# A change to a kernel

A Trainium2 kernel in raw Bass. Each change is traced through the code before it is run; then its result is given, and at the end why.

## The inputs

The reference program's inputs, by name, type and shape:

~~~text
x: float32 [6250, 256]
src: int32 [100000]
dst: int32 [100000]
edge_weight: float32 [100000]
L0_mix_Wqkv: float32 [768, 256]
L0_mix_bqkv: float32 [768]
L0_mix_Wproj: float32 [256, 256]
L0_mix_bproj: float32 [256]
L0_mix_temperature: float32 [1, 8, 1, 1]
L0_ffn_gate_w: float32 [256, 16]
L0_ffn_gate_b: float32 [16]
L0_ffn_w1: float32 [16, 256, 512]
L0_ffn_b1: float32 [16, 512]
L0_ffn_w2: float32 [16, 512, 256]
L0_ffn_b2: float32 [16, 256]
L0_ffn_gamma: float32 [256]
L0_ffn_beta: float32 [256]
~~~

## The kernel

This version passes the check below. Parts that the changes do not touch are left out, as marked.

~~~python
from contextlib import ExitStack
import concourse.bass as bass
from concourse import mybir
ALU = mybir.AluOpType
ACT = mybir.ActivationFunctionType
AX = mybir.AxisListType
F32 = mybir.dt.float32
I32 = mybir.dt.int32
BF16 = mybir.dt.bfloat16
U32 = mybir.dt.uint32
P = 128
N = 6250
E = 100000
C = 256
H, D = 8, 32
X = 16
F = 512
FC = F // P
NT = 50
NP = NT * P
EB = 8
GB = 12
NBK = 49
CT = 16
NCH = 49
ET = NCH * CT
assert ET * P >= E and NBK * P >= N
NB = 112
NRB = NB * EB // 64
assert NB * EB * P >= E + NBK * (2 * P - 1) and NRB * 64 == NB * EB
DUMMY = 1024 * P
CW = CT * P + P
WID = NBK * CT
TG = 112
NTG = WID // TG
assert TG * NTG == WID and TG % CT == 0
BEND = [7, 14, 21, 28, 35, 42, 47, 49]
OHA = 6
CAP = (ET + 4) * P
LW = DUMMY + NBK * CAP
BIG = 16384
DW = 48
NK = NBK
QB = 4
NQB = (NK + QB - 1) // QB
SKIP = 6
KE = 4
# ... lines 48 to 54 stand in the diff
U = 5
NU = NT // U
R = NP + P
ZW = C + 4
FT = 116
FTL = FT + 4
assert FT >= (2 * NP + X * (P - 1)) // P
ZR = X * R + 20 * P
def width(b):
    return min(QB, NK - QB * b)
def batch_of(c):
    return sum(c >= end for end in BEND)
def first_edge(z):
    if z >= 2 * NQB:
        return EP
    if z >= 2 * (NQB - 1):
        left = EP - KP - 2 * PER * (NQB - 1)
        return EP - left + (z % 2) * (left // 2)
    return KP + PER * z
def pair_order():
    order = [("edge", e) for e in range(KP)]
    for z in range(2 * NQB):
        mine = [("edge", e) for e in range(first_edge(z), first_edge(z + 1))]
        if z and z % 2 == 0:
            mine.insert(0, ("proj", QB * (z // 2 - 1)))
            mine.insert(2, ("proj", QB * (z // 2 - 1) + 2))
        order += mine
    order.append(("proj", NK - 1))
    return {what: i for i, what in enumerate(order)}
ORDER = pair_order()
PAIRS = len(ORDER)
def program(nc, x, srcT, dstT, wT, wqkvT, bqkv, wprojT, bproj, temp, gate_w, gate_b, w1, b1T, w2, b2,
            gamma, beta, out):
    with ExitStack() as ctx:
        def sb(name, shape, dt=F32):
            return ctx.enter_context(nc.sbuf_tensor(name, shape, dt))
        def sem(name):
            return ctx.enter_context(nc.semaphore(name))
        def sems(name, n):
# ... lines 94 to 101 left out
        bkt_dram = nc.dram_tensor("bkt_dram", [NRB, 64], I32).ap()
# ... lines 103 to 131 left out
        big = sb("big", [P, 2 * X * 1024])
        used = [0]
        def part(shape, dt=F32):
            n = 1
            for k in shape[1:]:
                n *= k
            a = big[:, used[0]:used[0] + n]
            used[0] += n
            if dt != F32:
                a = a.bitcast(dt)
            if len(shape) == 3:
                a = a.rearrange("p (a b) -> p a b", a=shape[1])
            if len(shape) == 4:
                a = a.rearrange("p (a b c) -> p a b c", a=shape[1], b=shape[2])
            return a
# ... lines 147 to 157 left out
        assert 15 * P <= 3 * NB * EB
        dstA = part([P, NB * EB], I32)
        locA = part([P, NB * EB])
        wA = part([P, NB * EB])
        iotaP = part([P, P])
        either = used[0]
        wqkv = part([P, 2, 3 * C])
        bqkv_b = part([P, 2 * C])
        scratch0 = used[0]
        qkvb = part([P, 2 * C])
        sq = part([P, 2 * C])
        ss = part([P, 2 * H])
        nrm = part([P, 2 * H])
        rn = part([P, 2 * H])
        kd = [part([P, H, DW]) for _ in range(2)]
        KX = 1 + 2 * P
        kx = [part([P, 2, KX]) for _ in range(2)]
        vb = [part([P, C]) for _ in range(2)]
        kk0 = part([P, H, 16, D])
        over = used[0]
        used[0] = either
        fin = [part([P, 512]) for _ in range(2)]
        ling = [part([P, 386]) for _ in range(2)]
        selT = part([P, 4, P])
        m2T = [part([P, 4, P]) for _ in range(2)]
        m16 = [part([P, P]) for _ in range(2)]
        linT = [part([P, P]) for _ in range(2)]
        gram = [part([P, P]) for _ in range(2)]
        gvec = [part([P, 1]) for _ in range(2)]
        cvec = [part([P, 1]) for _ in range(2)]
        qfree = used[0]
        used[0] = either
        dterm = part([P, 512])
        rden = part([P, 512])
        qT = [part([P, 512]) for _ in range(2)]
        assert used[0] <= either + 2308
        used[0] = qfree
        sqq = [part([P, 512]) for _ in range(2)]
        assert used[0] <= over - 4096
# ... lines 197 to 203 stand in the diff
        rows = big[:, ROW0:].rearrange("p (t c) -> p t c", t=NK)
        used[0] = late0
        rg = [part([P, P]) for _ in range(NRB)]
        assert used[0] <= ROW0
        win = [unsorted[:, P * k:P * (k + 1)] for k in range(14)]
        tailz = unsorted[:, 14 * P:15 * P]
        used[0] = scratch0
        wE = part([P, ET])
        bktB = part([P, ET // 2], BF16)
        packed = part([P, ET])
        iotaB = part([P, WID // 2], BF16).rearrange("p (b t) -> p b t", t=CT)
        Bm = [part([P, WID // 2], BF16).rearrange("p (b t) -> p b t", t=CT) for _ in range(2)]
        tri = part([P, WID // 2], BF16)
        bsel = part([P, NTG * NBK], BF16).rearrange("p (g m) -> p g m", g=NTG)
        onesB = part([P, P // 2], BF16)
        rankB = part([P, P // 2], BF16)
        ttS = [part([P, 4], BF16) for _ in range(2)]
        fold4 = part([P, 32])
        rawI = part([P, CT], I32)
        pkI = part([P, 2, CT], I32)
        pkF = [part([P, 2, CT]) for _ in range(2)]
        iotaC = part([P, CT])
        hit = part([P, CT, CT])
        lw = [part([P, CT, 2, CT]) for _ in range(2)]
        ohs0 = part([P, CT * P])
        ohs = [ohs0.rearrange("p (t s) -> p t s", t=CT), None]
        perm4 = [part([P, P]) for _ in range(2)]
        permC = [part([P, P]) for _ in range(2)]
        ntab = [part([P, 7, 2 * NBK]) for _ in range(2)]
        tab0 = used[0]
        cupI = part([P, 7, NBK], I32)
        ncolI = part([P, 7, NBK], I32)
        cend = part([P, 7, NBK])
        cbeg = part([P, 7, NBK])
        usel = part([P, 7, NBK])
        vsel = part([P, 7, NBK])
        msel = part([P, 7, NBK])
        reset = part([P, 7, NBK])
        brun = part([P, 8, NBK])
# ... lines 243 to 263 left out
        colj = part([P, NRB])
        rowj = part([P, NRB])
        row13 = part([P, NRB])
        bk13 = part([P, NRB])
        rpk = part([P, 2, 64], I32)
        assert used[0] <= ROW0, used[0]
        bk13I = sb("bk13I", [P, NRB], I32)
        idxr = sb("idxr", [P, NRB], I32)
# ... lines 272 to 274 left out
        sel13, sel13b = [ohs0[:, 1024 * m:1024 * m + NRB * NBK].rearrange("p (g b) -> p g b", g=NRB) for m in range(2)]
# ... lines 276 to 280 left out
        assert used[0] <= ROW0
# ... lines 282 to 300 left out
        tileB = late[0:1, 0:NB * EB].bitcast(I32)
# ... lines 302 to 349 left out
        ps_zT = [b6[:, 0:C], b7[:, 0:C]]
        ps_lg = [bank[0][:, 0:U * X], bank[3][:, 0:U * X]]
        ps_rk = bank[1][:, 0:U * X]
        ps_cnt = bank[2][:, 0:X]
        ps_hT = [bank[2], bank[3]]
        ps_y2 = [bqk[:, 0:C], bqk[:, 512:512 + C]]
        s_const = sem("s_const")
        s_cload = sem("s_cload")
        s_zz = sem("s_zz")
        s_rz = sem("s_rz")
        s_bp = sem("s_bp")
        s_bpe = sem("s_bpe")
        s_accb = sem("s_accb")
        s_B = sem("s_B")
        s_tt = sem("s_tt")
        s_ttS = sem("s_ttS")
        s_rank = sem("s_rank")
        s_tot = sem("s_tot")
        s_totS = sem("s_totS")
        s_pos = sem("s_pos")
        s_pk = sem("s_pk")
        s_oha0 = sem("s_oha0")
        s_oha = sem("s_oha")
        s_lw = sem("s_lw")
        s_perm = sem("s_perm")
        s_perm4 = sem("s_perm4")
        s_fold = sem("s_fold")
        s_foldS = sem("s_foldS")
        s_sort = sems("s_sort", 2)
        s_idxs = sem("s_idxs")
        s_win = sems("s_win", 7)
        s_scat = sem("s_scat")
        s_tailm = sem("s_tailm")
        s_idxt = sem("s_idxt")
        s_idxr = sem("s_idxr")
        s_rg = sems("s_rg", NRB // 2)
        s_rect = sem("s_rect")
        s_recs = sem("s_recs")
        s_bkt = sem("s_bkt")
# ... lines 389 to 394 stand in the diff
        s_act = sem("s_act")
        s_ask = sem("s_ask")
        s_xin = sems("s_xin", 2)
        s_xn = sem("s_xn")
        s_xnst = sem("s_xnst")
        s_d = sem("s_d")
        s_pair = sem("s_pair")
        s_gath = sems("s_gath", GB // 2)
        s_xTp = sem("s_xTp")
        s_xT = sem("s_xT")
        s_qkv = sem("s_qkv")
        s_bias = sem("s_bias")
        s_sq = sem("s_sq")
        s_kk = sem("s_kk")
        s_acc = sem("s_acc")
        s_mom = sem("s_mom")
        s_vb = sem("s_vb")
        s_qr = sem("s_qr")
        s_kx = sem("s_kx")
        s_kd = sem("s_kd")
        s_fin = sem("s_fin")
        s_finT = sem("s_finT")
        s_m2T = sem("s_m2T")
        s_corr = sem("s_corr")
        s_qT = sem("s_qT")
        s_qTc = sem("s_qTc")
        s_sel = sem("s_sel")
        s_feat = sem("s_feat")
        s_ym = sem("s_ym")
        s_R = sem("s_R")
        s_t = sem("s_t")
        s_den = sem("s_den")
        s_denr = sem("s_denr")
        s_o = sem("s_o")
        s_w = sem("s_w")
        s_gst = sem("s_gst")
        s_grt = sem("s_grt")
        s_gsc = sem("s_gsc")
        s_df = sem("s_df")
# ... lines 434 to 475 left out
        for what, i in ORDER:
# ... lines 477 to 479 left out
        def _(sp):
# ... lines 481 to 532 left out
            sp.dma_start(z_dram[X * R:, :].rearrange("(r p) c -> p r c", p=P),
                         padrow.unsqueeze(1).broadcast_to([P, 20, ZW])).then_inc(s_pz, 16)
# ... lines 535 to 579 left out
        def _(pool):
# ... lines 581 to 598 left out
            done(pool.iota(iotaP, [[1, P]], base=0, channel_multiplier=0, allow_small_or_imprecise_dtypes=True))
            done(pool.iota(iotaBf, [[1, NBK], [0, CT]], base=0, channel_multiplier=0, allow_small_or_imprecise_dtypes=True))
            done(pool.iota(pidx, [[0, 1]], base=0, channel_multiplier=1, allow_small_or_imprecise_dtypes=True))
            done(pool.iota(colj, [[64, NRB]], base=0, channel_multiplier=1, allow_small_or_imprecise_dtypes=True))
# ... lines 603 to 616 left out
            assert n[0] == NCONST
# ... lines 618 to 622 left out
            for m, end in enumerate(BEND):
# ... lines 624 to 632 left out
                if m == 0:
                    pool.wait_ge(s_bpe, 1)
                    pool.wait_ge(s_xn, NU)
                    for u in range(NU):
                        mine = acc[:, u * U:(u + 1) * U, :]
                        pool.tensor_tensor(mine, mine, bprojE.unsqueeze(1).broadcast_to([P, U, C]), ALU.add).then_inc(s_accb, 1)
# ... lines 639 to 655 left out
            for g in range(NRB):
# ... lines 657 to 659 left out
            pool.wait_ge(s_recs, NRB)
            pool.wait_ge(s_bktst, 16)
            pool.wait_ge(s_xnst, 16 * NU)
            for t in range(2 * EP):
                if t >= GB:
                    pool.wait_ge(s_pair, ORDER["edge", (t - GB) // 2] + 1)
# ... lines 666 to 688 left out
            for t in range(FT):
# ... lines 690 to 695 left out
                if 4 <= t < 4 + NT:
                    mine = acc[:, t - 4, :]
                    pool.tensor_tensor(mine, mine, beta_b[:], ALU.add).then_inc(s_xb, 1)
            pool.wait_ge(s_gb, 32)
            for u in range(NU):
                pool.wait_ge(s_fn, u + 1)
                pool.tensor_tensor(zc[u], zc[u], gamma_b.unsqueeze(1).broadcast_to([P, U, C]), ALU.mult).then_inc(s_gm, 1)
        @block.scalar
        def _(act):
# ... lines 705 to 720 left out
            def unit_root(u, q):
                answer(q, std5[:], mv[:, ds(u * U, U), 1:2].rearrange("p u o -> p (u o)"), ACT.Sqrt, bias=eps[:])
            def norm_rows(u):
                act.wait_ge(s_ask, 2 * u + 2)
                for j in range(min(U, NK - u * U)):
                    t = u * U + j
                    row = rows[:, ds(t, 1), :].rearrange("p o c -> p (o c)")
                    a = act.activation(row, acc[:, ds(t, 1), :].rearrange("p o c -> p (o c)"), ACT.Identity, scale=rstd[:, ds(t, 1)], bias=nbias[:, ds(t, 1)])
# ... lines 729 to 737 left out
                m = batch_of(c)
                act.wait_ge(s_tot, c + 1)
                if m >= 2:
                    act.wait_ge(s_idxs, m - 1)
                act.activation(ntab[m % 2][:, c - (BEND[m - 1] if m else 0), :], ps_tot, ACT.Copy).then_inc(s_totS, 1)
            def sort_perm(c):
                act.wait_ge(s_perm, c + 1)
                if c >= 2:
                    act.wait_ge(s_fold, c - 1)
                act.activation(perm4[c % 2], ps_perm, ACT.Copy).then_inc(s_perm4, 1)
            def sort_fold(c):
                act.wait_ge(s_fold, c + 1)
                if c >= 2:
                    act.wait_ge(s_sort[c % 2], 16 * (c // 2))
                act.activation(permC[c % 2][0:32, :], ps_fold, ACT.Copy).then_inc(s_foldS, 1)
            def sort_slots(c):
                act.wait_ge(s_pk, c + 1)
                if c >= 2:
                    act.wait_ge(s_perm, c - 1)
                for t in range(OHA):
                    act.activation(ohs[c % 2][:, t, :], iotaP, ACT.Square, scale=-1.0, bias=pkF[c % 2][:, 1, t:t + 1]
                                   ).then_inc(s_oha0, 1)
                act.wait_ge(s_oha0, OHA * (c + 1))
                mine = ohs[c % 2][:, 0:OHA, :]
                act.activation(mine, mine, ACT.Relu, scale=-1.0, bias=ones[:, 0:1]).then_inc(s_oha, 1)
            sort_totals(0)
            sort_table(0)
            for c in range(NCH):
                if c:
                    sort_perm(c - 1)
                if c < NCH - 1:
                    sort_totals(c + 1)
                sort_slots(c)
                if c < NCH - 1:
                    sort_table(c + 1)
                if c:
                    sort_fold(c - 1)
                if c < NU:
                    unit_root(c, 2 * c)
                if 0 < c <= NU:
# ... lines 778 to 788 stand in the diff
                act.activation(vb[k], bqk[:, 2 * C:3 * C], ACT.Copy).then_inc(s_vb, 1)
                act.activation(sq, qkvb, ACT.Square).then_inc(s_sq, 1)
# ... lines 791 to 802 stand in the diff
                act.wait_ge(s_qT, z + 1)
                if z >= 2:
                    act.wait_ge(s_ym, 16 * (z - 1))
                    act.wait_ge(s_t, z - 1)
                act.activation(qT[z % 2][:, 0:n], ps_X[:, 0:n], ACT.Copy)
# ... lines 808 to 814 stand in the diff
                        if m >= 8:
                            act.wait_ge(s_ym, m - 7)
# ... lines 817 to 822 stand in the diff
            def gate_root(u):
                act.wait_ge(s_gst, u + 1)
                act.activation(std5[:], mv[:, u * U:(u + 1) * U, 1:2].rearrange("p u o -> p (u o)"), ACT.Sqrt, bias=eps[:]
                               ).then_inc(s_grt, 1)
            def gate_z(u):
                k = u % 2
                act.wait_ge(s_gsc, u + 1)
                if u >= 2:
                    act.wait_ge(s_zst[k], 16 * (u // 2))
                for j in range(U):
                    t = u * U + j
                    if u >= 2:
                        act.wait_ge(s_zsc[k][j], 32 * (u // 2))
                    act.activation(zt5[k][:, j, 0:C], acc[:, t, :], ACT.Identity, scale=rstd[:, t:t + 1], bias=nbias[:, t:t + 1]
                                   ).then_inc(s_z, 1)
            def gate_exp(u):
                act.wait_ge(s_df, u + 1)
                act.activation(ew[:], df[:], ACT.Exp).then_inc(s_ew, 1)
            def gate_turn(u):
                for j in range(U):
                    g = (U * (u % 2) + j) % 2
                    act.wait_ge(s_zTp, u * U + j + 1)
                    act.activation(zT[g], ps_zT[g].rearrange("p (c n) -> p c n", c=2), ACT.Copy).then_inc(s_zT, 1)
            for u in range(NU):
                gate_root(u)
                if u:
                    gate_exp(u - 1)
                gate_z(u)
                gate_turn(u)
            gate_exp(NU - 1)
            act.wait_ge(s_dz, 4)
            act.wait_ge(s_tab, 1)
            with act.Fori(X // 2, X) as e:
                row = act.value_load(tailI[0:1, ds(e, 1)], min_val=0, max_val=X * R - P)
                act.dma_start(z_dram[ds(row, P), :], padrow).then_inc(s_tail, 16)
            def evac_zT(t, k):
                act.wait_ge(f_zT, t + 1)
                act.activation(zT[k % 2], ps_zT[k % 2].rearrange("p (c n) -> p c n", c=2), ACT.Copy).then_inc(f_zTe, 1)
            def weigh(t, k):
                act.wait_ge(f_yo, t + 3)
                act.wait_ge(f_meta, t + 1)
                act.activation(yo[k], yo[k], ACT.Copy, scale=wslot[k][:]).then_inc(f_ys, 1)
            def expert(t, k):
                ex = act.value_load(expI[0:1, ds(t, 1)], min_val=0, max_val=X - 1)
                act.wait_ge(f_hT, t + 1)
                for c in range(FC):
                    a = act.activation(hT[k % 2][:, c, :], ps_hT[k % 2][:, c * P:(c + 1) * P], ACT.Relu,
                                       bias=b1c[:, ds(ex * FC + c, 1)])
# ... lines 871 to 884 left out
            def combine_root(u):
                act.wait_ge(s_cst, u + 1)
                act.activation(std5[:], mv[:, u * U:(u + 1) * U, 1:2].rearrange("p u o -> p (u o)"), ACT.Sqrt, bias=eps[:]
                               ).then_inc(s_crt, 1)
            def combine_rows(u):
                act.wait_ge(s_csc, u + 1)
                for j in range(U):
                    t = u * U + j
                    a = act.activation(zc[u][:, j, :], zc[u][:, j, :], ACT.Identity, scale=rstd[:, t:t + 1], bias=nbias[:, t:t + 1])
# ... lines 894 to 898 left out
        def _(v):
# ... lines 900 to 912 left out
            def loop(first, last, body):
                start = base[0] + n[0]
                per = body_steps[body]
                with v.Fori(first, last) as i:
                    base[0], n[0] = start + (i - first) * per, 0
                    body(i, False)
                    assert n[0] == per, n[0]
# ... lines 920 to 953 left out
            def count(c):
# ... lines 955 to 957 left out
                v.tensor_tensor(Bm[k], bktB[:, c * CT:(c + 1) * CT].unsqueeze(1).broadcast_to([P, NBK, CT]), iotaB,
                                ALU.is_equal).then_inc(s_B, 1)
# ... lines 960 to 1014 left out
            def sort_chunk(c):
# ... lines 1016 to 1031 left out
                at = mark(v.tensor_tensor(hit, iotaC.unsqueeze(1).broadcast_to([P, CT, CT]),
                                          pkF[k][:, 0, :].unsqueeze(2).broadcast_to([P, CT, CT]), ALU.is_equal))
                mark(v.tensor_tensor(ohs[k][:, OHA:CT, :], iotaP.unsqueeze(1).broadcast_to([P, CT - OHA, P]),
                                     pkF[k][:, 1, OHA:CT].unsqueeze(2).broadcast_to([P, CT - OHA, P]), ALU.is_equal))
                need(at)
                mark(v.tensor_tensor(lw[k][:, :, 0, :], hit, packed[:, sl].unsqueeze(2).broadcast_to([P, CT, CT]), ALU.mult))
                mark(v.tensor_tensor(lw[k][:, :, 1, :], hit, wE[:, sl].unsqueeze(2).broadcast_to([P, CT, CT]), ALU.mult))
# ... lines 1039 to 1045 left out
            def sort_setup():
# ... lines 1047 to 1062 left out
                mark(v.tensor_scalar(bsel[:, :, 0:NBK], bselI, p16, None, ALU.is_equal))
                mark(v.tensor_scalar(bsel[:, :, NBK:2 * NBK], bselI, p16, None, ALU.is_gt))
                mark(v.tensor_scalar(fold4, iotaP[:, 0:32], pm32, None, ALU.is_equal))
# ... lines 1066 to 1068 left out
                mark(v.tensor_scalar(brun[:, 0, :], iotaP[:, 0:NBK], float(CAP), float(DUMMY), ALU.mult, ALU.add))
                mark(v.tensor_scalar(bbase, iotaP[:, 0:NBK], float(CAP), float(DUMMY), ALU.mult, ALU.add))
# ... lines 1071 to 1073 left out
                mark(v.tensor_scalar(gbase, iotaP[:, 0:7], float(2 * CW), None, ALU.mult))
                mark(v.scalar_tensor_tensor(out=colj, in0=hi64.broadcast_to([P, NRB]), scalar=-64.0, in1=colj, op0=ALU.mult, op1=ALU.add))
                mark(v.tensor_scalar(wrapF, selR, float(D), -float(D), ALU.is_ge, ALU.mult))
                mark(v.tensor_scalar(selI, selI, pm32, None, ALU.is_equal))
# ... lines 1078 to 1081 left out
                mark(v.scalar_tensor_tensor(out=gbase, in0=hi64.broadcast_to([P, 7]), scalar=float(CW), in1=gbase, op0=ALU.mult, op1=ALU.add))
                mark(v.tensor_scalar(tailw, colp, float(NBK), float(P), ALU.is_ge, ALU.mult))
                mark(v.scalar_tensor_tensor(out=rowj, in0=hi64.broadcast_to([P, NRB]), scalar=float(LW // P), in1=colj, op0=ALU.mult, op1=ALU.add))
# ... lines 1085 to 1088 left out
                mark(v.tensor_scalar(wrapF, wrapF, pm32, None, ALU.is_equal))
                v.wait_ge(s_bp, 1)
                v.tensor_tensor(bprojE, bproj_b, ps_bp, ALU.add).then_inc(s_bpe, 1)
                join()
                mark(v.tensor_tensor(tailw, tailw, wordo, ALU.add))
                mark(v.tensor_tensor(sel.rearrange("p g f -> p (g f)"), wrapF.rearrange("p s i -> p (s i)"),
                                     selI.rearrange("p s i -> p (s i)"), ALU.add))
                join()
            def sort_finish():
                last = brun[:, BEND[-1] - BEND[-2], :]
                mark(v.scalar_tensor_tensor(out=jsel, in0=iotaP[:, 0:NBK], scalar=colp, in1=last, op0=ALU.is_equal, op1=ALU.mult, accum_out=off))
                link(v.tensor_tensor(fsel, last, bbase, ALU.subtract))
                link(v.tensor_tensor(idxt[:, 0:1], off, tailw, ALU.add))
                v.tensor_scalar(idxt[:, 1:2], idxt[:, 0:1], float(P), None, ALU.add).then_inc(s_idxt, 1)
                link(v.tensor_scalar(fcupI, fsel, 255.0, None, ALU.add))
                link(v.tensor_scalar(fncolI, fcupI, 8, None, ALU.arith_shift_right))
                link(v.tensor_scalar(fncolI, fncolI, 1, None, ALU.arith_shift_left))
                link(v.tensor_tensor_scan(fend, ones[:, 0:NBK], fncolI, 0.0, ALU.mult, ALU.add))
                link(v.tensor_tensor(fbeg, fend, fncolI, ALU.subtract))
                mark(v.scalar_tensor_tensor(out=fsel, in0=bbase, scalar=1.0 / P, in1=fbeg, op0=ALU.mult, op1=ALU.subtract))
                join()
                mark(v.tensor_scalar(fsel, fsel, -128.0, None, ALU.add))
                wide = [P, NRB, NBK]
                v.wait_ge(s_perm, NCH)
                mark(v.tensor_tensor(sel13, fend.unsqueeze(1).broadcast_to(wide), colj.unsqueeze(2).broadcast_to(wide), ALU.is_gt))
                mark(v.tensor_tensor(sel13b, fbeg.unsqueeze(1).broadcast_to(wide), colj.unsqueeze(2).broadcast_to(wide), ALU.is_gt))
                join()
                mark(v.tensor_reduce(bk13, sel13, AX.X, ALU.add))
                link(v.tensor_tensor(sel13b, sel13, sel13b, ALU.subtract))
                link(v.tensor_tensor(sel13b, sel13b, fsel.unsqueeze(1).broadcast_to(wide), ALU.mult))
                link(v.tensor_reduce(row13, sel13b, AX.X, ALU.add))
                v.tensor_tensor(idxr[:], row13, rowj, ALU.add).then_inc(s_idxr, 1)
                v.tensor_scalar(bk13I[:], bk13, -1.0, float(NBK), ALU.mult, ALU.add).then_inc(s_bkt, 1)
            def unpack():
                for g in range(NRB):
                    cols = slice(64 * g, 64 * (g + 1))
                    v.wait_ge(s_rect, g + 1)
                    mark(v.tensor_copy(wA[:, cols], ps_rec[g % 2][:, 64:P]))
                    link(v.tensor_copy(rpk[:, 0, :], ps_rec[g % 2][:, 0:64]))
                    mark(v.tensor_scalar(dstA[:, cols], rpk[:, 0, :], 7, None, ALU.arith_shift_right))
                    link(v.tensor_scalar(rpk[:, 1, :], rpk[:, 0, :], 127, None, ALU.bitwise_and))
# ... lines 1130 to 1142 stand in the diff
                mine = flat(acc[:, ds(bk, 1), :])
                v.wait_ge(s_pair, p + 1)
                v.wait_ge(s_add, ADDS[p])
                v.tensor_tensor(mine, mine, ps_pair[p % 2][:, 0:C], ALU.add).then_inc(s_add, 1)
            def collect_proj(i):
                p = ORDER["proj", i]
                v.wait_ge(s_pair, p + 1)
# ... lines 1150 to 1161 stand in the diff
                                       window(kd[k], h * DW + 1, [[1, 16], [1, D]]), ALU.mult)
            def key_turn(s):
                k = s % 2
                e = KE * (s - SKIP)
                def edges(a, b):
                    if s >= SKIP:
                        for i in range(a, b):
                            edge(e + i)
                v.wait_ge(s_qkv, s + 1)
                if s:
                    v.wait_ge(s_kk, s)
# ... lines 1173 to 1179 stand in the diff
                v.sem_inc(s_ask, 1)
                if s >= SKIP:
                    collect_edge(2 * e)
                v.wait_ge(s_act, NU + s + 1)
                link(v.tensor_scalar(nrm, nrm, EPS_N, None, ALU.max))
                link(v.reciprocal(rn, nrm))
                link(v.tensor_tensor(rn, rn, fac, ALU.mult))
                if s == NK - 1:
                    link(v.tensor_scalar(rn[:, H:2 * H], rn[:, H:2 * H], vmask, None, ALU.mult))
                qh = qkvb[:, 0:C].rearrange("p (h d) -> p h d", h=H)
                kh = qkvb[:, C:2 * C].rearrange("p (h d) -> p h d", h=H)
                rq = rn[:, 0:H].unsqueeze(2)
                rk_ = rn[:, H:2 * H].unsqueeze(2)
                if s >= 2:
                    v.wait_ge(s_acc, s - 1)
                    v.wait_ge(s_kx, s - 1)
                mark(v.tensor_tensor(kd[k][:, :, 0:D], kh, rk_.broadcast_to([P, H, D]), ALU.mult))
                mark(v.tensor_tensor(kd[k][:, :, D:DW], kh[:, :, 0:16], rk_.broadcast_to([P, H, 16]), ALU.mult))
                if s == 0:
                    v.wait_ge(s_xnst, 16 * NU)
                v.tensor_tensor(qrow(s).rearrange("p (h d) -> p h d", h=H), qh, rq.broadcast_to([P, H, D]), ALU.mult
                                ).then_inc(s_qr, 1)
                join()
                v.sem_inc(s_kd, 1)
                for h in range(3):
                    shifted(k, h)
                edges(1, 2)
                for h in range(3, 6):
                    shifted(k, h)
                edges(2, 3)
                shifted(k, 6)
                shifted(k, 7).then_inc(s_kk, 1)
                edges(3, KE)
            def finish_moments():
                v.wait_ge(s_acc, NK)
                for a in range(2):
                    mark(v.tensor_scalar(fin[a], bank[a][:], 0.5, None, ALU.mult))
                    mark(v.tensor_copy(ling[a], bank[2 + a][:, 0:386]))
                join()
# ... lines 1219 to 1246 left out
            def query_half(z):
                b, a = z // 2, z % 2
                n = P * width(b)
                mine = [e for what, e in ORDER if what == "edge" and first_edge(z) <= e < first_edge(z + 1)]
                go = iter(mine)
                def next_edge():
                    e = next(go, None)
                    if e is not None:
                        edge(e)
# ... lines 1256 to 1276 left out
                for e in go:
                    edge(e)
# ... lines 1279 to 1291 left out
            def gate_back(u):
                k = u % 2
                v.wait_ge(s_lg, u + 1)
                link(v.tensor_tensor(lg[:], ps_lg[k].rearrange("p (u e) -> p u e", u=U),
                                     gb_b[:].unsqueeze(1).broadcast_to([P, U, X]), ALU.add))
# ... lines 1297 to 1306 left out
                for m in range(2):
                    mark(v.tensor_tensor(oh[m], iota16[:].unsqueeze(1).broadcast_to([P, U, X]),
                                         idf[:, :, m:m + 1].broadcast_to([P, U, X]), ALU.is_equal))
# ... lines 1310 to 1323 left out
                link(v.tensor_scalar(wsum[:], ew[:], 1.0, None, ALU.add))
                link(v.reciprocal(wsum[:], wsum[:]))
                link(v.tensor_tensor(wlow[:], ew[:], wsum[:], ALU.mult))
                mark(v.tensor_tensor(zt5[k][:, :, C + 2], wsum[:], wlow[:], ALU.subtract))
                mark(v.tensor_copy(zt5[k][:, :, C + 3], wlow[:]))
                v.wait_ge(s_rk, u + 1)
                mark(v.tensor_tensor(crun[:], crun[:], csum[:], ALU.add))
                link(v.tensor_tensor(rk, ps_rk.rearrange("p (u e) -> p u e", u=U),
                                     base16[:].unsqueeze(1).broadcast_to([P, U, X]), ALU.add))
                for m in range(2):
                    link(v.tensor_tensor(pk, rk, oh[m], ALU.mult))
                    link(v.tensor_reduce(posf[:, :, m:m + 1], pk, AX.X, ALU.add))
                v.tensor_copy(idxz[k][:], posf[:]).then_inc(s_idxz, 1)
            def combine_front(u):
                v.wait_ge(s_zl[u // 2], 64)
                link(v.tensor_tensor(zc[u], zc[u], z1[u], ALU.add))
                row_stats(lambda j: zc[u][:, j, :], mv[:, u * U:(u + 1) * U, :])
                v.sem_inc(s_cst, 1)
            def combine_out(u):
                v.wait_ge(s_gm, u + 1)
                v.tensor_tensor(zc[u], zc[u], acc[:, u * U:(u + 1) * U, :], ALU.add).then_inc(s_fo, 1)
            body_steps = {}
            v.wait_ge(s_cload, NCLOAD)
            v.wait_ge(s_const, NCONST)
            mark(v.tensor_scalar(fac[:, 0:H], temp_b, SCALE * SCALE, None, ALU.mult))
            mark(v.memset(fac[:, H:2 * H], SCALE))
            mark(v.memset(ssc[:, 0:H], SCALE * SCALE))
            mark(v.memset(ssc[:, H:2 * H], 1.0))
            mark(v.memset(crun[:], 0.0))
            join()
            sort_setup()
            for c in range(NCH):
                sort_chunk(c)
            sort_finish()
            v.wait_ge(s_zz, 16 * (NU + 2))
            v.wait_ge(s_accb, NU)
            for k in range(2):
                link(v.memset(kx[k][:, :, 0:1], 1.0))
            for s in range(SKIP):
# ... lines 1363 to 1370 stand in the diff
            for z in range(2 * NQB):
                query_half(z)
            collect_proj(NK - 1)
            v.wait_ge(s_add, ADDS[PAIRS])
            gate_front(0)
            scales(0, s_grt, s_gsc)
            for u in range(NU):
                if u < NU - 1:
                    gate_front(u + 1)
                gate_back(u)
            join()
            v.sem_inc(s_cc, 1)
            v.wait_ge(s_cnt, 1)
            v.wait_ge(s_dz, 4)
            link(v.tensor_copy(cntR[:], ps_cnt))
            link(v.tensor_tensor(tailI[:], cntR[0:1, :], base16[0:1, :], ALU.add))
            v.sem_inc(s_tab, 1)
            link(v.tensor_tensor(cmpc, cntR[:].unsqueeze(2).broadcast_to([P, X, NT]),
                                 thr.unsqueeze(1).broadcast_to([P, X, NT]), ALU.is_gt))
            link(v.tensor_reduce(ntl, cmpc, AX.X, ALU.add))
            link(v.tensor_tensor_scan(endt, ones[:, 0:X], ntl, 0.0, ALU.mult, ALU.add))
            link(v.tensor_tensor(cmpt, endt.unsqueeze(1).broadcast_to([P, FTL, X]),
                                 tau.unsqueeze(2).broadcast_to([P, FTL, X]), ALU.is_le))
            link(v.tensor_reduce(etau, cmpt, AX.X, ALU.add))
            link(v.tensor_tensor(cmpt[0:1], cmpt[0:1], ntl[0:1, :].unsqueeze(1).broadcast_to([1, FTL, X]), ALU.mult))
            link(v.tensor_reduce(stau, cmpt[0:1], AX.X, ALU.add))
            link(v.tensor_tensor(stau, tau[0:1, :], stau, ALU.subtract))
            mark(v.tensor_scalar(expI, etau[0:1, :], float(X - 1), None, ALU.min))
            link(v.tensor_scalar(eregR, etau[0:1, :], float(R), None, ALU.mult))
            link(v.scalar_tensor_tensor(out=rowI, in0=stau, scalar=float(P), in1=eregR, op0=ALU.mult, op1=ALU.add))
            v.sem_inc(s_tab, 1)
            def copy_w(t, k, first=False):
                ex = v.value_load(expI[0:1, ds(t, 1)], min_val=0, max_val=X - 1)
                if not first:
                    v.wait_ge(f_hT, t - 1)
                v.tensor_copy(w1c[k % 2], w1s[:, ds(ex, 1), :, :].rearrange("p o c f -> p (o c) f")).then_inc(f_w, 1)
            def meta(t, k, i):
                v.wait_ge(s_ztin[k % 2], 32 * i + 16 * (k // 2 + 1))
                k, i = k % 4, i + k // 4
# ... lines 1410 to 1412 left out
                link(v.scalar_tensor_tensor(out=wmask[:], in0=zt[k % 2][:, C + 1:C + 2], scalar=etau[:, ds(t, 1)],
                                            in1=zt[k % 2][:, C + 2:C + 3], op0=ALU.is_equal, op1=ALU.mult))
# ... lines 1415 to 1447 left out
        def _(pe):
# ... lines 1449 to 1458 left out
            def rank(c):
# ... lines 1460 to 1466 left out
                for g in range(NTG):
                    held = ttS[k][0:TG, g:g + 1].broadcast_to([TG, P])
# ... lines 1469 to 1475 left out
                for g in range(NTG):
                    a = pe.matmul(ps_tot, ttS[k][0:TG, g:g + 1].broadcast_to([TG, P]), bsel[0:TG, g, :], start=(g == 0),
# ... lines 1478 to 1480 left out
                k = c % 2
                pe.wait_ge(s_lw, c + 1)
                pe.wait_ge(s_oha, c + 1)
                if c:
                    pe.wait_ge(s_perm4, c)
                for t in range(CT):
                    a = pe.matmul(ps_perm[32 * (t % 4):32 * (t % 4 + 1), :], lw[k][:, t].rearrange("p w c -> p (w c)"),
                                  ohs[k][:, t, :], start=(t < 4), stop=(t >= CT - 4), skip_group_check=True)
                a.then_inc(s_perm, 1)
            def fold(c):
                pe.wait_ge(s_perm4, c + 1)
                if c:
                    pe.wait_ge(s_foldS, c)
                pe.matmul(ps_fold, fold4, perm4[c % 2], start=True, stop=True).then_inc(s_fold, 1)
            for c in range(2):
                a = pe.matmul(ps_bp, bvT[:, c:c + 1].broadcast_to([P, P]), wproj[:, c, :], start=(c == 0), stop=(c == 1))
            a.then_inc(s_bp, 1)
            pe.wait_ge(s_bpe, 1)
            totals(0)
            rank(0)
            for c in range(NCH):
                if c < NCH - 1:
                    totals(c + 1)
                    rank(c + 1)
                if c:
                    fold(c - 1)
                permute(c)
            fold(NCH - 1)
            def turn_records():
                for g in range(NRB):
                    pe.wait_ge(s_rg[g // 2], 32)
                    if g >= 2:
                        pe.wait_ge(s_recs, g - 1)
                    pe.transpose(ps_rec[g % 2], rg[g], ident[:]).then_inc(s_rect, 1)
            def open_pair(p):
                if p >= 2:
                    pe.wait_ge(s_add, ADDS[p - 1])
            def edge(e):
                p = ORDER["edge", e]
# ... lines 1520 to 1526 stand in the diff
                a.then_inc(s_pair, 1)
            def proj(i):
                p = ORDER["proj", i]
                b = i // QB
                pe.wait_ge(s_o, 2 * b + 2)
                open_pair(p)
                for j in range(min(2, NK - i)):
                    cols = slice(P * (i + j - QB * b), P * (i + j - QB * b + 1))
                    for c in range(2):
                        a = pe.matmul(ps_pair[p % 2][:, C * j:C * (j + 1)], oT[b % 2][c][:, cols], wproj[:, c, :],
                                      start=(c == 0), stop=(c == 1))
                a.then_inc(s_pair, 1)
            def moments(s, part_):
                k = s % 2
                if part_ == 0:
                    pe.wait_ge(s_kk, s + 1)
                    pe.wait_ge(s_vb, s + 1)
                    pe.wait_ge(s_kx, s + 1)
                if part_ < 2:
                    for j in range(4):
                        h = 4 * part_ + j
                        pe.matmul(bank[part_][D * j:D * (j + 1), :], vb[k][:, D * h:D * (h + 1)],
                                  kk[k][:, h].rearrange("p s i -> p (s i)"), start=(s == 0), stop=(s == NK - 1),
                                  skip_group_check=True)
                else:
                    for c in range(2):
                        pe.matmul(bank[2 + c][:, 0:KX], vb[k][:, P * c:P * (c + 1)], kx[k][:, c, :], start=(s == 0), stop=False,
                                  skip_group_check=True)
                        a = pe.matmul(bank[2 + c][:, KX:KX + 1 + P], kx[k][:, c, 1:1 + P], kx[k][:, c, 0:1 + P], start=False,
                                      stop=(s == NK - 1), skip_group_check=True)
                    a.then_inc(s_acc, 1)
            def turn_xn(s):
                if s:
                    pe.wait_ge(s_bias, s + 1)
                for c in range(2):
                    a = pe.transpose(ps_xT[:, c * P:(c + 1) * P], rows[:, s, c * P:(c + 1) * P], ident[:])
                a.then_inc(s_xTp, 1)
            def project_in(s):
                pe.wait_ge(s_xT, s + 1)
# ... lines 1566 to 1571 left out
            def key_turn(s):
                def edges(a, b):
                    if s >= SKIP:
                        for i in range(a, b):
                            edge(KE * (s - SKIP) + i)
# ... lines 1577 to 1594 left out
            for s in range(SKIP):
                key_turn(s)
            turn_records()
            for s in range(SKIP, NK):
# ... lines 1599 to 1644 left out
            def query_half(z):
                b, c = z // 2, z % 2
                n = P * width(b)
                go = iter(range(first_edge(z), first_edge(z + 1)))
                def next_edge():
                    e = next(go, None)
                    if e is not None:
                        edge(e)
# ... lines 1653 to 1677 left out
                for e in go:
                    edge(e)
# ... lines 1680 to 1701 left out
            def rank(u):
                pe.wait_ge(s_cc, u + 1)
                pe.matmul(ps_rk, upper[:], cc.rearrange("p u e -> p (u e)"), start=True, stop=False, skip_group_check=True)
                pe.matmul(ps_rk.rearrange("p (u e) -> p u e", u=U), ones[:], crun[:].unsqueeze(1).broadcast_to([P, U, X]),
                          start=False, stop=False, skip_group_check=True)
                for j in range(U - 1):
                    later = U - 1 - j
                    a = pe.matmul(ps_rk[:, (j + 1) * X:U * X].rearrange("p (u e) -> p u e", u=later), ones[:],
                                  cc[:, j:j + 1, :].broadcast_to([P, later, X]), start=False, stop=(j == U - 2),
# ... lines 1711 to 1751 left out
def kernel(x, src, dst, edge_weight, L0_mix_Wqkv, L0_mix_bqkv, L0_mix_Wproj, L0_mix_bproj, L0_mix_temperature,
# ... lines 1753 to 1756 left out
    def edges(a, fill=0):
        a = np.asarray(a)
        full = np.full((ET * P,), fill, a.dtype)
        full[:E] = a
# ... lines 1761 to 1779 left out
~~~

## The check

Each version is built for the chip and then run in the instruction-level simulator with its race detector on. The run must end, and the outputs must be finite and agree with the reference within bounds. A version can fail by a data race, a semaphore race, a deadlock, NaN or inf, wrong values, a read of memory that it has not written, or a refusal by the build. The simulator fills memory that was never written with NaN and refuses most reads of bytes that still belong to an earlier tile.

## Change 1, to the kernel above

~~~diff
--- before.py
+++ after.py
@@ -48,7 +48,7 @@
 KP = (NK - SKIP) * KE
 EP = 440
 PER = 11
-assert 2 * EP <= NB * EB and 2 * EP * P >= E + NBK * (2 * P - 1)
+assert EP % 2 == 0 and 2 * EP <= NB * EB and 2 * EP * P >= E + NBK * (2 * P - 1)
 SCALE = float(D) ** 0.25
 EPS_N = 1e-12
 EPS_LN = 1e-5
@@ -197,7 +197,8 @@
         used[0] = over
         oT0 = [part([P, 512]) for _ in range(2)]
         late0 = used[0]
-        wd = [part([P, P]) for _ in range(2 * EB)]
+        wdA = part([P, 2 * EB, P])
+        wd = [wdA[:, k, :] for k in range(2 * EB)]
         gx = [part([P, C]) for k in range(GB)]
         ROW0 = 2 * X * 1024 - NK * C
         assert used[0] <= ROW0, used[0]
@@ -389,6 +390,7 @@
         s_bktst = sem("s_bktst")
         s_bktld = sem("s_bktld")
         s_add = sem("s_add")
+        s_off = sem("s_off")
         s_etab = sem("s_etab")
         s_zero = sem("s_zero")
         s_dve = sem("s_dve")
@@ -778,11 +780,20 @@
                     norm_rows(c - 1)
             sort_perm(NCH - 1)
             sort_fold(NCH - 1)
+            def offsets(q):
+                if 4 * q < 2 * EP:
+                    if 4 * q >= 2 * EB:
+                        act.wait_ge(s_pair, ORDER["edge", 2 * q - EB + 1] + 1)
+                    act.wait_ge(s_recs, NRB)
+                    for t in range(4 * q, 4 * q + 4):
+                        act.activation(wd[t % (2 * EB)], iotaP, ACT.Square, scale=-1.0, bias=locA[:, t:t + 1]).then_inc(s_off, 1)
             def evac_xT(s, k):
                 act.wait_ge(s_xTp, s + 1)
                 act.activation(xT[k], ps_xT.rearrange("p (c n) -> p c n", c=2), ACT.Copy).then_inc(s_xT, 1)
             def key_turn(s):
                 k = s % 2
+                if s >= SKIP:
+                    offsets(2 * (s - SKIP) + 2)
                 act.wait_ge(s_bias, s + 2)
                 if s >= 2:
                     act.wait_ge(s_acc, s - 1)
@@ -791,12 +802,17 @@
                 answer(NORM_ASKS + s, nrm, ss, ACT.Sqrt)
                 if s < NK - 1:
                     evac_xT(s + 1, 1 - k)
+                if s >= SKIP:
+                    offsets(2 * (s - SKIP) + 3)
                 act.wait_ge(s_kd, s + 1)
                 kh = kd[k][:, :, 0:D].rearrange("p (a h) d -> p a h d", a=2)
                 act.activation(kx[k][:, :, 1:1 + P].rearrange("p a (h d) -> p a h d", h=4), kh, ACT.Copy)
                 act.activation(kx[k][:, :, 1 + P:KX].rearrange("p a (h d) -> p a h d", h=4), kh, ACT.Square).then_inc(s_kx, 1)
             evac_xT(0, 0)
             for s in range(NK):
+                if s == SKIP:
+                    offsets(0)
+                    offsets(1)
                 key_turn(s)
             def turn_q(z):
                 n = P * width(z // 2)
@@ -808,7 +824,10 @@
                 act.activation(sqq[z % 2][:, 0:n], ps_X[:, 0:n], ACT.Square).then_inc(s_qTc, 1)
             def query_half(z):
                 n = P * width(z // 2)
+                mine = [e // 2 + 2 for e in range(first_edge(z), first_edge(z + 1)) if e % 2 == 0]
                 for g in range(4):
+                    for q in mine[g:g + 1]:
+                        offsets(q)
                     for h in range(4):
                         m = 16 * z + 4 * g + h
                         act.wait_ge(s_sel, m + 1)
@@ -817,6 +836,8 @@
                         act.activation(feat[g % 2][h][:, 0:n], bank[h][:, 0:n], ACT.Square).then_inc(s_feat, 1)
                     if g == 2 and z < 2 * NQB - 1:
                         turn_q(z + 1)
+                for q in mine[4:]:
+                    offsets(q)
             turn_q(0)
             for z in range(2 * NQB):
                 query_half(z)
@@ -1130,13 +1151,13 @@
                     v.tensor_copy(locA[:, cols], rpk[:, 1, :]).then_inc(s_recs, 1)
             def qrow(t):
                 return flat(rows[:, ds(t, 1), :])
-            def weight(t):
-                if t >= 2 * EB:
-                    v.wait_ge(s_pair, ORDER["edge", (t - 2 * EB) // 2] + 1)
-                if t % 64 == 0:
-                    v.wait_ge(s_recs, t // 64 + 1)
-                v.tensor_scalar(wd[t % (2 * EB)], iotaP, locA[:, t:t + 1], wA[:, t:t + 1], ALU.is_equal, ALU.mult
-                                ).then_inc(s_d, 1)
+            def weights(q):
+                if 4 * q < 2 * EP:
+                    mine = wdA[:, 4 * q % (2 * EB):4 * q % (2 * EB) + 4, :]
+                    v.wait_ge(s_off, 4 * (q + 1))
+                    v.scalar_tensor_tensor(out=mine, in0=mine, scalar=0.0,
+                                           in1=wA[:, 4 * q:4 * q + 4].unsqueeze(2).broadcast_to([P, 4, P]),
+                                           op0=ALU.is_equal, op1=ALU.mult).then_inc(s_d, 1)
             def collect_edge(t):
                 p = ORDER["edge", t // 2]
                 bk = v.value_load(tileB[0:1, t:t + 1], min_val=0, max_val=NT - 1)
@@ -1150,12 +1171,9 @@
                 for j in range(min(2, NK - i)):
                     v.wait_ge(s_add, ADDS[p] + j)
                     v.tensor_tensor(tile(i + j), tile(i + j), ps_pair[p % 2][:, C * j:C * (j + 1)], ALU.add).then_inc(s_add, 1)
-            def weights(e):
-                for t in (2 * e + EB, 2 * e + EB + 1):
-                    if t < 2 * EP:
-                        weight(t)
             def edge(e):
-                weights(e)
+                if e % 2 == 0:
+                    weights(e // 2 + 2)
                 collect_edge(2 * e)
             def shifted(k, h):
                 return v.tensor_tensor(kk[k][:, h], window(kd[k], h * DW, [[0, 16], [1, D]]),
@@ -1173,7 +1191,7 @@
                     v.wait_ge(s_sq, s)
                 v.tensor_tensor(qkvb, bqk[:, 0:2 * C], bqkv_b, ALU.add).then_inc(s_bias, 1)
                 if s >= SKIP:
-                    weights(e)
+                    weights(e // 2 + 2)
                 v.wait_ge(s_sq, s + 1)
                 link(v.tensor_reduce(ss, sq.rearrange("p (g d) -> p g d", d=D), AX.X, ALU.add))
                 link(v.scalar_tensor_tensor(out=ss, in0=ss, scalar=1e-30, in1=ssc, op0=ALU.max, op1=ALU.mult))
@@ -1363,8 +1381,8 @@
                 key_turn(s)
             unpack()
             v.wait_ge(s_bktld, 16)
-            for t in range(EB):
-                weight(t)
+            weights(0)
+            weights(1)
             for s in range(SKIP, NK):
                 key_turn(s)
             finish_moments()
@@ -1520,7 +1538,8 @@
                 open_pair(p)
                 for j in range(2):
                     t = 2 * e + j
-                    pe.wait_ge(s_d, t + 1)
+                    if e % 2 == 0 and j == 0:
+                        pe.wait_ge(s_d, e // 2 + 1)
                     if j == 0:
                         pe.wait_ge(s_gath[e % (GB // 2)], 32 * (e // (GB // 2) + 1))
                     a = pe.matmul(ps_pair[p % 2][:, 0:C], wd[t % (2 * EB)], gx[t % GB], start=(j == 0), stop=(j == 1))
~~~

### Trace

1. Hunks in order.
 - The assert gains `EP % 2 == 0`; EP = 440.
 - `wd` becomes 16 views of one part `wdA` [P,16,P], at the same offset and size.
 - New semaphore `s_off`.
 - ACT gains `offsets(q)`, which writes four `wd` slots from `iotaP` and `locA`. It is called in `key_turn`, before turn SKIP and in `query_half`.
 - DVE `weight(t)` becomes `weights(q)`, one `scalar_tensor_tensor` over four slots with `wA`, and `s_d` counts quads.
 - `edge`, `key_turn` and the first fill call by quads.
 - PE waits on `s_d` only at even `e`, as `e // 2 + 1`.

2. Layout. The old list took 16 × 128 words from `late0`. `part([P, 2 * EB, P])` takes 2048 words at the same place, so `gx` does not move. In `weights`, `4 * q % (2 * EB)` is 0, 4, 8 or 12, and +4 never passes 16. Slots written by `t % 16` for t = 4q..4q+3 are the same four. No space changes.

3. Arithmetic. ACT forms (loc − i)² with scale −1 and the bias column. Both are small integers in fp32, so the result is zero only at i = loc. DVE then computes (x == 0.0) · w, with `wA[:, 4q:4q+4]` broadcast over the last dim: [P,4,P] for all three operands. In place and elementwise, fp32, SBUF, starting in one quadrant. `Square` with this bias form is already used in `sort_slots`. Old and new values agree.

4. Are the slots free when ACT writes them? Quad q replaces quad q−4, read by edges 2q−8 and 2q−7. The wait is `ORDER["edge", 2 * q - EB + 1] + 1`, and EB = 8 gives edge 2q−7, the later one. q=4 waits for edge 1, q=88 for edge 169, q=219 for edge 431. DVE's earlier write of those slots is ordered too: it raised `s_d`, PE waited, and the matmul raised `s_pair`. This closes both hazards.

5. Who owned these bytes before the first quads? `rg` also starts at `late0`, so `rg[0..13]` lie under `wd[0..13]`. ACT now writes there, and the list of waits for q < 4 holds only `s_recs >= NRB`. `unpack` raises `s_recs` for g after `s_rect >= g+1`, so value 14 means all fourteen transposes have read `rg`. The older sort scratch lies before that on the same chain. `locA` is complete at the same value.

6. The removed DVE wait on `s_recs`. It ordered `locA`, which DVE no longer reads. DVE does read `wA`, written by a `mark`ed copy in `unpack`. The reader now waits on `s_off`, which follows `s_recs` at 14, and a `link` follows each `wA` copy before that increment. `tileB` is still covered by `s_bktld`; ACT does not touch it, and `collect_edge` reads it during all the edges, so it cannot share bytes with `wd`.

7. Counts. `s_off` rises by one per slot on one FIFO engine, so `4 * (q + 1)` means quad q is complete. DVE issues quads 0, 1, then e//2+2. Turn s = 6+j has e = 4j and issues 2j+2 in its body and 2j+3 at `edges(2, 3)`. ACT issues 2j+2 and 2j+3 in the same order. Turn 48 ends with 87. The query halves start at edge 172, quad 88. Half 23 holds edges 425..435 and ends with 434, quad 219; quad 220 fails `4 * q < 2 * EP` (880 < 880) on both engines. PE edge 439 waits for `s_d` 220, which quads 0..219 supply. No edge lacks weights; an odd edge uses the quad its even neighbour waited for.

8. Can the key turns lock? ACT in turn 6+j first waits for edge 4j−3, then for `s_bias`. DVE raises that bias only after collecting edge 4j−1 in the turn before, so the new wait is weaker than the old one behind it. `offsets(2j+3)` waits for edge 4j−1, also already collected. DVE at `edges(2, 3)` now needs ACT past `evac_xT(s+1)`, hence PE past `turn_xn(s+1)`. Might that transpose sit behind `moments(s)`? `moments(s)` waits for `s_kx`, which ACT raises after that evacuation, so the transpose must come first. PE's edges 4j..4j+3 need quads 2j and 2j+1 from earlier, and collection of at most edge 4j+1, which precedes the new DVE wait. No cycle.

9. The start. ACT reaches `offsets(0)` after key turn 5 is complete. PE's `turn_records` and DVE's `unpack` come after turn 5 in their own queues and need nothing of ACT's turn 6. DVE then waits at `weights(0)` with ACT free to deliver. No lock.

10. Query halves. In half 0 the quads are 88..93 for edge positions 0, 2, 4, 6, 8, 10; ACT does one before each g and two after. At g = 2 it waits for position 1, at g = 3 for position 3. In half 1 (edges 183..193) the quads belong to positions 1, 3, 5, 7, 9; g = 3 waits for position 4. So PE must have issued five edges before it blocks on the last features. Conversely DVE at position 8 of an even half needs ACT past all sixteen features, so PE must not need position 10 (it needs 8 collected) before its last selection matmul. The placement of `next_edge()` on PE and DVE is left out, so neither limit can be settled. The printed loops `for e in go: edge(e)` finish each half's edges within that half, so ACT's tail waits (positions 7 and 8 at most) do not reach into the next half.

11. `turn_q(z + 1)` at g = 2 waits for `s_t >= z`. If DVE raises it within its half z−1, as the printed names suggest, it depends only on quads ACT issued before; the lines are left out. `s_pair`, `s_recs` and `s_off` have ordered sources in the printed lines, so no new race on them appears.

12. Weighing. The riskiest new access is ACT's write of `wd` over `rg` and over slots PE has just read; `act.wait_ge(s_recs, NRB)` and the wait for edge 2q−7 close it. The remaining risk is a hang in the query halves from the interleaving in unseen lines; a spread of about two to three edges per g meets both limits. The forecast is that the version passes.

Verdict before the run: it passes the check (chance of passing: 80 in 100).

### Result

The version passed the check. It also gave the right result on a Trainium2 chip.

## Why change 1 passed

A near version failed with a data race:

~~~text
RaceCondition: Single-core race (core 0)
WRITE(big) without proper synchronization with prior op READ(big) which is PE instruction #2311, but this WRITE is only synchronized with PE instructions through #2310.
Prior Instruction I-27129 :  PE Matmult wait:S[s_rg0]>=32 out=[dt.float32@b67_set+512:[[1024, 128], [1, 128]]] in=[dt.float32@ident_set:[[128, 128], [1, 128]], dt.float32@big_set+15199:[[32768, 128], [1, 128]]] start_tensor_calc=True stop_tensor_calc=True is_transpose=True tile_size=(128, 128) tile_position=(0, 0)  update:S[s_rect]++1
[cut]
~~~

From that version to this one:

~~~diff
--- before.py
+++ after.py
@@ -49,5 +49,5 @@
 EP = 440
 PER = 11
-assert PER <= 15 and EP % 2 == 0 and 2 * EP <= NB * EB and 2 * EP * P >= E + NBK * (2 * P - 1)
+assert EP % 2 == 0 and 2 * EP <= NB * EB and 2 * EP * P >= E + NBK * (2 * P - 1)
 SCALE = float(D) ** 0.25
 EPS_N = 1e-12
@@ -785,5 +785,5 @@
                     if 4 * q >= 2 * EB:
                         act.wait_ge(s_pair, ORDER["edge", 2 * q - EB + 1] + 1)
-                    act.wait_ge(s_recs, 4 * q // 64 + 1)
+                    act.wait_ge(s_recs, NRB)
                     for t in range(4 * q, 4 * q + 4):
                         act.activation(wd[t % (2 * EB)], iotaP, ACT.Square, scale=-1.0, bias=locA[:, t:t + 1]).then_inc(s_off, 1)
@@ -827,5 +827,5 @@
                 mine = [e // 2 + 2 for e in range(first_edge(z), first_edge(z + 1)) if e % 2 == 0]
                 for g in range(4):
-                    for q in mine[2 * g:2 * g + 2]:
+                    for q in mine[g:g + 1]:
                         offsets(q)
                     for h in range(4):
@@ -837,4 +837,6 @@
                     if g == 2 and z < 2 * NQB - 1:
                         turn_q(z + 1)
+                for q in mine[4:]:
+                    offsets(q)
             turn_q(0)
             for z in range(2 * NQB):
~~~

The riskiest place is the start of `wdA`. `rg` and `wd` both begin at `late0` and step by P words, so `wd[0..13]` cover `rg[0..13]`, which PE still reads in `turn_records`. In the kernel before the change DVE wrote `wd`, and for the first sixteen slots its `weight(t)` waited only for `s_recs` at `t // 64 + 1`, which is 1. It was safe because `unpack()` stood earlier in the DVE queue and had waited for `s_rect` up to NRB.

The change moves the first write to ACT, which has no such history. `act.wait_ge(s_recs, NRB)` replaces it: DVE raises `s_recs` for g only after `s_rect >= g + 1`, so 14 covers every transpose. It also covers all of `locA`.

The near version waited for `4 * q // 64 + 1`, which is 1 for q = 0. That orders ACT only after the transpose of `rg[0]`. The message reports a write of `big` synchronised through PE #2310 against the read by #2311, a transpose with `S[s_rg0]>=32` and `S[s_rect]++1`. It is likely that #2311 reads `rg[1]` and the writer is the `Square` into `wd[1]`; the message does not name the writer. The deciding rule, that one compute engine's write over bytes that another engine reads needs a wait covering the reader, comes from the message and the code.

Later slot reuse is closed by the wait for edge 2q−7.

The trace in hindsight. The forecast was right. Step 5 decided it: `rg` lies under `wd`, and value 14 of `s_recs` means all transposes have read it; the near run shows the smaller value races. Step 10's "positions 7 and 8 at most" is false: in half 0 the last quad, 93, waits for edge 179, position 7, and in half 1 quad 98 waits for edge 189, position 6, so 8 never occurs. Step 7's "PE edge 439 waits for `s_d` 220" is also false: PE waits only at even `e`, so edge 438 makes that wait and edge 439 has none of its own; the conclusion stands. Step 6 rested on the unseen helper `link` and, for `tileB`, on how it is used, since its address is not printed; step 10 rested on the left-out `next_edge()` placement; step 11 guessed who raises `s_t`. The pass settles the doubt about a hang in the query halves for this spread.

To carry over. When the first write to reused bytes moves to another engine, check every wait the old engine had already made in its queue, and that the new engine's wait covers the last reader of the old data, not only the data it needs itself.
